# A change to a kernel

A Trainium2 kernel in Tile. Each change is traced through the code before it is run; then its result is given, and at the end why.

## The kernel

This version passes the check below. Parts that the changes do not touch are left out, as marked.

~~~python
from contextlib import ExitStack
import concourse.bass as bass
import concourse.tile as tile
from concourse import mybir
from concourse.bass import ds
from concourse.masks import make_identity
from concourse._compat import with_exitstack
F32 = mybir.dt.float32
I32 = mybir.dt.int32
BF16 = mybir.dt.bfloat16
AF = mybir.ActivationFunctionType
ALU = mybir.AluOpType
AX = mybir.AxisListType
ENG = mybir.EngineType
P = 128
D = 64
L = 3
T = 4
CH = T * P
BIG = 1.0e30
M_INIT = -1.0e20
NONE = 1.0e6
EPS = 1e-5
W = 32
BITS = 5
FAR = 2.0**100
GS = 4
LB = 4
FB = 6
KB = 8
PICKS = (1, 2)
LEAD = 4
# ... lines 33 to 52 left out
):
    nc = tc.nc
    N = out.shape[0]
    NB = x.shape[0] // P
    NC = dst.shape[0]
    GS = 4
    groups = [(g, min(GS, NB - g)) for g in range(0, NB, GS)]
    J = -(-NC * NB // P)
    const = ctx.enter_context(tc.tile_pool(name="const", bufs=1))
    dram = ctx.enter_context(tc.tile_pool(name="dram", bufs=1, space=bass.MemoryType.DRAM))
    state = ctx.enter_context(tc.tile_pool(name="state", bufs=1))
    psum = ctx.enter_context(tc.tile_pool(name="psum", bufs=2, space=bass.MemoryType.PSUM))
    def ps(tag):
        return psum.tile([P, 512], F32, tag=tag, name=f"ps_{tag}")
    ident = const.tile([P, P], F32, name="ident")
    make_identity(nc, ident)
    wcat = const.tile([D, L, 3 * D], F32, name="wcat")
    bcat = const.tile([P, L, 3 * D], F32, name="bcat")
# ... lines 71 to 74 left out
    wq = const.tile([D, L, D], F32, name="wq")
    nc.sync.dma_start(wq, Wq.rearrange("l i o -> i l o"))
    bqT = const.tile([D, L], F32, name="bqT")
    with nc.allow_non_contiguous_dma(reason="three columns"):
        nc.scalar.dma_start(bqT, bq.rearrange("l o -> o l"))
    we = const.tile([D, L, D], F32, name="we")
    nc.sync.dma_start(we, We.rearrange("l i o -> i l o"))
    ev = const.tile([P, L, D], F32, name="ev")
    nc.sync.dma_start(ev[D:P], We.rearrange("l i o -> i l o"))
    eq = const.tile([D, L, P], F32, name="eq")
# ... lines 85 to 90 left out
    gb = const.tile([P, L - 1, 2, D], F32, name="gb")
    nc.scalar.dma_start(gb[:, :, 0, :], gamma.partition_broadcast(P))
    nc.scalar.dma_start(gb[:, :, 1, :], beta.partition_broadcast(P))
    eps = const.tile([P, 1], F32, name="eps")
    nc.vector.memset(eps, EPS)
    src_sb = const.tile([P, NC * T], I32, name="src_sb")
    nc.scalar.dma_start(src_sb, src)
    y = state.tile([P, NB, D], F32, name="y")
    nc.sync.dma_start(y, x.rearrange("(b p) d -> p b d", p=P))
    sk = state.tile([P, NB, D], F32, name="sk")
    qq = state.tile([P, NB * P], F32, name="qq")
    acc = state.tile([P, NB * P], F32, name="acc")
    meta = state.tile([P, NB, 3], F32, name="meta")
    pairs = dram.tile([P * J, 2], I32, name="pairs")
    n_pairs = const.tile([1, 1], I32, name="n_pairs")
    with tc.tile_pool(name="plan", bufs=1) as plan:
        NK = -(-NC // P)
        rows = plan.tile([P, NK, CH], I32, name="rows")
        first = plan.tile([P, NK], F32, name="first")
        last = plan.tile([P, NK], F32, name="last")
# ... lines 111 to 118 left out
        base = plan.tile([P, NB], F32, name="base")
        nc.gpsimd.iota(base, pattern=[[P, NB]], base=0, channel_multiplier=0, allow_small_or_imprecise_dtypes=True)
        chunk = plan.tile([P, NK], F32, name="chunk")
        nc.gpsimd.iota(chunk, pattern=[[P, NK]], base=0, channel_multiplier=1, allow_small_or_imprecise_dtypes=True)
        c_lo = plan.tile([P, NK], F32, name="c_lo")
        nc.vector.tensor_scalar(c_lo, chunk, -NONE, None, ALU.add)
        c_hi = plan.tile([P, NK], F32, name="c_hi")
        nc.vector.tensor_scalar(c_hi, chunk, 1.0, None, ALU.add)
        p_lo, p_hi = ps("a"), ps("s")
        for k in range(NK):
            has = plan.tile([P, NB], F32, tag="has", bufs=2, name="has")
            nc.vector.tensor_scalar(has, base, first[:, k : k + 1], None, ALU.is_gt)
            nc.vector.scalar_tensor_tensor(has, base, last[:, k : k + 1], has, ALU.is_le, ALU.mult)
            for col, p in ((c_lo, p_lo), (c_hi, p_hi)):
                m = plan.tile([P, NB], F32, tag="m", bufs=4, name="m")
                nc.vector.tensor_scalar(m, has, col[:, k : k + 1], None, ALU.mult)
                nc.tensor.transpose(p[:NB, k * P : (k + 1) * P], m, ident)
        span = plan.tile([NB, 3], F32, name="span")
# ... lines 137 to 141 left out
        ones = plan.tile([NB, P], F32, name="ones")
        nc.vector.memset(ones, 1.0)
        spread = plan.tile([NB, 2, P], F32, name="spread")
        nc.vector.tensor_scalar(spread[:, 0, :], ones, span[:, 0:1], None, ALU.mult)
        nc.vector.tensor_scalar(spread[:, 1, :], ones, span[:, 2:3], None, ALU.mult)
        upto = plan.tile([NB, NB], F32, name="upto")
# ... lines 148 to 154 left out
        end = plan.tile([P, NB], F32, name="end")
        nc.vector.tensor_copy(end, p_end[:, :NB])
        shift = plan.tile([P, NB], F32, name="shift")
        nc.vector.tensor_copy(shift, p_first[:, :NB])
        step = plan.tile([P, NB], F32, name="step")
# ... lines 160 to 162 left out
        pair = plan.tile([P, J], F32, name="pair")
        nc.gpsimd.iota(pair, pattern=[[1, J]], base=0, channel_multiplier=J, allow_small_or_imprecise_dtypes=True)
        of_b = plan.tile([P, J], F32, name="of_b")
        nc.vector.memset(of_b, 0.0)
        of_c = plan.tile([P, J], F32, name="of_c")
        nc.vector.tensor_scalar(of_c, pair, shift[:, 0:1], None, ALU.add)
        for b in range(NB - 1):
            past = plan.tile([P, J], F32, tag="past", bufs=2, name="past")
# ... lines 171 to 173 left out
        both = plan.tile([P, J, 2], I32, name="both")
# ... lines 175 to 187 left out
    def norm(pool, t, i):
        stat = pool.tile([P, NB], F32, tag="stat", name="stat", bufs=2)
        sq = pool.tile([P, NB, D], F32, tag="sq", name="sq", bufs=1)
        nc.vector.tensor_reduce(stat, t, AX.X, ALU.add)
        nc.vector.tensor_scalar(stat, stat, 1.0 / D, None, ALU.mult)
        nc.vector.tensor_tensor(t, t, stat.unsqueeze(2).to_broadcast([P, NB, D]), ALU.subtract)
        nc.scalar.activation(sq, t, AF.Square)
        var = pool.tile([P, NB], F32, tag="stat", name="var", bufs=2)
        nc.vector.tensor_reduce(var, sq, AX.X, ALU.add)
        nc.scalar.activation(var, var, AF.Sqrt, bias=eps, scale=1.0 / D)
        nc.vector.reciprocal(var, var)
        nc.vector.tensor_tensor(t, t, var.unsqueeze(2).to_broadcast([P, NB, D]), ALU.mult)
        if i is not None:
            for k, op in ((0, ALU.mult), (1, ALU.add)):
                nc.vector.tensor_tensor(t, t, gb[:, i, k : k + 1, :].to_broadcast([P, NB, D]), op)
    for layer in range(L):
        table = dram.tile([NB * P, 2 * D], F32, name=f"table{layer}")
        with tc.tile_pool(name=f"node{layer}", bufs=2) as work:
            for g, n in groups:
# ... lines 207 to 209 left out
                xT = work.tile([D, GS * P], F32, name="xT")
# ... lines 211 to 213 left out
                qT = work.tile([D, GS * P], F32, name="qT")
# ... lines 215 to 218 left out
                kv = work.tile([P, GS, 2 * D], F32, name="kv")
# ... lines 220 to 237 left out
        with tc.tile_pool(name=f"ahead{layer}", bufs=1) as ahead, tc.tile_pool(name=f"edge{layer}", bufs=2) as work:
# ... lines 239 to 246 left out
                feat = pipe.intermediate_tile([P, T, 3 * D], F32, name="feat")
# ... lines 248 to 260 left out
            def attend(pipe, iv, loaded):
# ... lines 262 to 269 left out
                cur = work.tile([P, 3], F32, name="cur", bufs=3)
                nc.vector.tensor_copy(cur, meta[:, ds(b, 1), :])
                q = work.tile([P, P], F32, name="q", bufs=3)
# ... lines 273 to 276 left out
                featT = work.tile([P, CH], F32, name="featT")
# ... lines 278 to 280 left out
                score = work.tile([P, CH], F32, name="score")
                nc.vector.tensor_scalar(score, to, cur[:, 0:1], -BIG, ALU.not_equal, ALU.mult)
                new = work.tile([P, 2], F32, name="new", bufs=3)
# ... lines 284 to 293 left out
                neg = work.tile([P, 1], F32, name="neg", bufs=3)
                nc.vector.tensor_scalar(neg, new[:, 0:1], -1.0, None, ALU.mult)
                keep = work.tile([P, 1], F32, name="keep", bufs=3)
                nc.scalar.activation(keep, cur[:, 1:2], AF.Exp, bias=neg)
                total_p = work.tile([P, 1], F32, name="total_p", bufs=3)
                prob = work.tile([P, CH], F32, name="prob")
# ... lines 300 to 303 left out
                probT = work.tile([P, CH], F32, name="probT")
                nc.vector.tensor_copy(probT, p_t)
                p_g = ps("g")
                for t in range(T):
                    vals = feat[:, t, :].rearrange("p (a d) -> p a d", d=D)[:, 0:3:2, :]
                    nc.tensor.matmul(
                        p_g[:, :P], probT[:, t * P : (t + 1) * P], vals, start=(t == 0), stop=(t == T - 1)
                    )
                nc.vector.scalar_tensor_tensor(
                    acc[:, ds(b * P, P)], acc[:, ds(b * P, P)], keep, p_g[:, :P], ALU.mult, ALU.add
                )
                nc.vector.scalar_tensor_tensor(new[:, 1:2], cur[:, 2:3], keep, total_p, ALU.mult, ALU.add)
                nc.vector.tensor_copy(meta[:, ds(b, 1), 1:3], new)
            tc.For_i_pipelined([load, attend], 0, total, pool=ahead, unroll=8)
        with tc.tile_pool(name=f"post{layer}", bufs=2) as work:
            inv = work.tile([P, NB], F32, name="inv", bufs=1)
            nc.vector.tensor_scalar(inv, meta[:, :, 2], 1.0e-30, None, ALU.max)
            nc.vector.reciprocal(inv, inv)
            for g, n in groups:
                w = work.tile([P, GS, P], F32, name="w")
                nc.vector.tensor_tensor(
                    w[:, :n, :],
                    acc[:, g * P : (g + n) * P].rearrange("p (j c) -> p j c", c=P),
                    inv[:, g : g + n].unsqueeze(2).to_broadcast([P, n, P]),
                    ALU.mult,
                )
                pt = ps("a")
                for j in range(n):
                    nc.tensor.transpose(pt[:, j * P : (j + 1) * P], w[:, j, :], ident)
                wT = work.tile([P, GS * P], F32, name="wT")
                nc.scalar.copy(wT[:, : n * P], pt[:, : n * P])
                po = ps("g")
                for j in range(n):
                    nc.tensor.matmul(
                        po[:, j * D : (j + 1) * D], wT[:, j * P : (j + 1) * P], ev[:, layer, :], start=True, stop=True
                    )
                nc.vector.tensor_tensor(
                    y[:, g : g + n, :],
                    po[:, : n * D].rearrange("p (j d) -> p j d", d=D),
                    sk[:, g : g + n, :],
                    ALU.add,
                )
# ... lines 346 to 348 left out
    with tc.tile_pool(name="end", bufs=1) as work:
        x0 = work.tile([P, NB, D], F32, name="x0")
        nc.sync.dma_start(x0, x.rearrange("(b p) d -> p b d", p=P))
        top = work.tile([P, NB], F32, name="top")
        nc.vector.tensor_reduce(top, y, AX.X, ALU.max)
        nc.vector.tensor_tensor(y, y, top.unsqueeze(2).to_broadcast([P, NB, D]), ALU.subtract)
        ex = work.tile([P, NB, D], F32, name="ex")
        nc.scalar.activation(ex, y, AF.Exp)
        lse = work.tile([P, NB], F32, name="lse")
        nc.vector.tensor_reduce(lse, ex, AX.X, ALU.add)
        nc.scalar.activation(lse, lse, AF.Ln)
        nc.vector.tensor_tensor(y, y, lse.unsqueeze(2).to_broadcast([P, NB, D]), ALU.subtract)
        nc.vector.tensor_tensor(y, y, x0, ALU.add)
        norm(work, y, None)
# ... lines 363 to 387 left out
):
    nc = tc.nc
    N = out.shape[0]
    NB = x.shape[0] // P
    NC = dst.shape[0]
    NK = -(-NC // P)
    R = P + 2
    end = max(0, NB - 2)
    groups = [(g, min(GS, end - g)) for g in range(0, end, GS)] + [(end, NB - end)]
    done = []
    for g, n in groups:
        f = min(1.0, (g + n) * P / N)
        slack = 1.0 + 6.0 * (NC * CH * f * (1.0 - f)) ** 0.5 / CH
        done.append(min(NC, int(-(-f * NC // 1) + slack)))
    done[-1] = NC
    batches = [(c, min(LB, NC - c)) for c in range(0, NC, LB)]
    units = list(batches)
    if units[-1][1] > 1:
        c, m = units.pop()
        units += [(c, m - 1), (c + m - 1, 1)]
    unit_of = [(u, j) for u, (c, m) in enumerate(units) for j in range(m)]
    const = ctx.enter_context(tc.tile_pool(name="const", bufs=1))
    dram = ctx.enter_context(tc.tile_pool(name="dram", bufs=1, space=bass.MemoryType.DRAM))
    state = ctx.enter_context(tc.tile_pool(name="state", bufs=1))
    psum = ctx.enter_context(tc.tile_pool(name="psum", bufs=2, space=bass.MemoryType.PSUM))
    inputs = ctx.enter_context(tc.tile_pool(name="inputs", bufs=2))
    picks = ctx.enter_context(tc.tile_pool(name="picks", bufs=2))
    feats = ctx.enter_context(tc.tile_pool(name="feats", bufs=FB))
    tos = ctx.enter_context(tc.tile_pool(name="tos", bufs=3))
    turns = ctx.enter_context(tc.tile_pool(name="turns", bufs=1))
    ahead = ctx.enter_context(tc.tile_pool(name="ahead", bufs=3))
    work = ctx.enter_context(tc.tile_pool(name="work", bufs=2))
    small = ctx.enter_context(tc.tile_pool(name="small", bufs=3))
    nodes = ctx.enter_context(tc.tile_pool(name="nodes", bufs=2))
    def ps(tag):
        return psum.tile([P, 512], F32, tag=tag, name=f"ps_{tag}", bufs={"a": 3, "x": 2}.get(tag, 1))
    xins = [inputs.tile([P, NB, D], F32, name="xin")]
    start = inputs.tile([P, NB, D], F32, name="xin").rearrange("p b d -> p (b d)")
    MOST = max(PICKS)
    def picked(layer, k):
        return PICKS[k % len(PICKS)] if batches[k][1] == LB and (layer or k >= LEAD) else 0
    xts = [x] + [dram.tile([NB * P, D], F32, name=f"x{i}") for i in range(1, L)]
    HEAD = FB * LB * T
    src_a = const.tile([P, HEAD], I32, name="src_a")
    nc.sync.dma_start(src_a, src[:, :HEAD])
    src_b = const.tile([P, NC * T], I32, name="src_b")
    loaded = {}
    def fetch(layer, k):
        c0, m = batches[k]
        feat = feats.tile([P, LB, T, 2 * D], F32, name="feat")
        nc.sync.dma_start(
            feat[:, :m, :, D:].rearrange("p c t d -> p (c t) d"),
            ea[c0 : c0 + m].rearrange("c (t p) d -> p (c t) d", p=P),
        )
        loaded[layer, k] = feat
    def gather(layer, k):
        c0, m = batches[k]
        feat = loaded[layer, k]
        index = src_a if (c0 + m) * T <= HEAD else src_b
        for c in range(m):
            for t in range(T):
                if m == LB and c * T + t >= LB * T - picked(layer, k):
                    continue
                i = (c0 + c) * T + t
                nc.gpsimd.indirect_dma_start(
                    out=feat[:, c, t, :D],
                    out_offset=None,
                    in_=xts[layer][:, :],
                    in_offset=bass.IndirectOffsetOnAxis(ap=index[:, i : i + 1], axis=0),
                )
    ident = const.tile([P, P], F32, name="ident")
    make_identity(nc, ident)
    count = const.tile([P, 1], F32, name="count")
# ... lines 461 to 463 left out
    for k in range(NK):
        n = min(P, NC - k * P)
        nc.sync.dma_start(rows[k][:n, :], dst[k * P : k * P + n, :])
    ke = const.tile([D, 2, L, D], F32, name="ke")
    nc.scalar.dma_start(ke[:, 0], Wk.rearrange("l i o -> i l o"))
    nc.scalar.dma_start(ke[:, 1], We.rearrange("l i o -> i l o"))
    wq = const.tile([D, L, D], F32, name="wq")
    nc.scalar.dma_start(wq, Wq.rearrange("l i o -> i l o"))
    bqT = const.tile([D, L], F32, name="bqT")
    bkT = const.tile([D, L], F32, name="bkT")
# ... lines 474 to 476 left out
    ws = const.tile([D, L, D + 1], F32, name="ws")
    nc.scalar.dma_start(ws[:, :, :D], Ws.rearrange("l i o -> i l o"))
    sb = const.tile([P, L, D + 1], F32, name="sb")
    nc.scalar.dma_start(sb[:, :, :D], bs.partition_broadcast(P))
    def rows_of(g, n):
        y = nodes.tile([P, GS, D], F32, name="xr")[:, :n]
        nc.sync.dma_start(y, x[g * P : (g + n) * P, :].rearrange("(j p) d -> p j d", p=P))
        return y
    def enter(b0, b1):
        nc.sync.dma_start(xins[0][:, b0:b1], x[b0 * P : b1 * P, :].rearrange("(j p) d -> p j d", p=P))
# ... lines 487 to 493 left out
    spans = dram.tile([NK * P, 2], F32, name="spans")
    places = dram.tile([NC, BITS + 1, CH], BF16, name="places")
    base = const.tile([1, NC], I32, name="base")
    ends = turns.tile([1, NC, 2], F32, name="ends")
    span = const.tile([P, NK, 2], F32, name="span")
    tables = [dram.tile([(NB + 1) * P, R], F32, name=f"part{h}") for h in range(2)]
    empty = const.tile([P, R], F32, name="empty")
    qq = dram.tile([P, (NB + 1) * P], F32, name="qq")
    sk = state.tile([P, NB, D + 1], F32, name="sk")
    eps = const.tile([P, 1], F32, name="eps")
    def locate(k):
        n = min(P, NC - k * P)
        place = turns.tile([P, CH], F32, name="place")
        nc.vector.tensor_scalar(place[:n], rows[k][:n], float(N), span[:n, k, 0:1], ALU.min, ALU.subtract)
        bits = turns.tile([P, BITS + 1, CH], BF16, name="bits")
        nc.vector.memset(bits[:, BITS, :], 1.0)
        for b in reversed(range(BITS)):
            nc.vector.tensor_scalar(bits[:n, b, :], place[:n], 2.0**b, None, ALU.is_ge)
            if b:
                nc.vector.scalar_tensor_tensor(place[:n], bits[:n, b, :], -(2.0**b), place[:n], ALU.mult, ALU.add)
            yield
        nc.sync.dma_start(places[k * P : k * P + n], bits[:n])
    own = const.tile([P, 1], F32, name="own")
    nc.vector.tensor_copy(own, count)
    bit = const.tile([P, BITS + 1], F32, name="bit")
    for b in (6, 5) + tuple(reversed(range(BITS))):
        h = bit[:, min(b, BITS) : min(b, BITS) + 1]
        nc.vector.tensor_scalar(h, own, 2.0**b, None, ALU.is_ge)
        nc.vector.scalar_tensor_tensor(own, h, -(2.0**b), own, ALU.mult, ALU.add)
# ... lines 523 to 525 left out
    code = const.tile([P, LB * (BITS + 1)], F32, name="code")
    nc.vector.memset(code, 0.0)
    for j in range(LB):
        nc.vector.tensor_copy(
            code[j * W : (j + 1) * W, j * (BITS + 1) : (j + 1) * (BITS + 1)], bit[j * W : (j + 1) * W, :]
        )
    pc = ps("a")
    nc.tensor.transpose(pc[: LB * (BITS + 1), :P], code, ident)
    codeT = const.tile([LB * (BITS + 1), P], BF16, name="codeT")
    nc.vector.tensor_scalar(codeT, pc[: LB * (BITS + 1), :P], FAR, None, ALU.mult)
    nc.vector.memset(eps, EPS)
    nc.vector.memset(empty, 0.0)
    nc.vector.memset(empty[:, P : P + 1], -M_INIT)
    nc.vector.memset(span, 0.0)
    for k in range(NK):
        n = min(P, NC - k * P)
        nc.vector.tensor_reduce(span[:n, k, 0:1], rows[k][:n, :], AX.X, ALU.min)
        nc.vector.tensor_reduce(span[:n, k, 1:2], rows[k][:n, :], AX.X, ALU.max)
    nc.vector.tensor_scalar(span, span, float(N), None, ALU.min)
    nc.scalar.dma_start(qq[:, NB * P :], empty[:, :P])
    nc.sync.dma_start(spans.rearrange("(k p) two -> p k two", p=P), span)
# ... lines 547 to 549 left out
    eq = const.tile([D, L, P], F32, name="eq")
    def widen(i):
        pw = ps("a")
        for h in range(2):
            nc.tensor.transpose(pw[:D, h * D : (h + 1) * D], ke[:, h, i, :], ident[:D, :D])
        nc.vector.tensor_copy(eq[:, i, :], pw[:D, :P])
        nc.tensor.transpose(pw[:D, P : P + D], wq[:, i, :], ident[:D, :D])
        wqT = turns.tile([D, D], F32, name="wqT")
        nc.vector.tensor_copy(wqT, pw[:D, P : P + D])
        nc.tensor.matmul(pw[:D, P + D : P + D + 1], wqT, bkT[:, i : i + 1], start=True, stop=True)
        nc.tensor.matmul(
            pw[:, P + D + 1 : P + D + 2],
            bqT[:, i : i + 1].to_broadcast([D, P]),
            bkT[:, i : i + 1],
            start=True,
            stop=True,
        )
        nc.vector.tensor_scalar(ws[:, i, D:], pw[:D, P + D : P + D + 1], D**-0.5, None, ALU.mult)
        nc.vector.tensor_scalar(sb[:, i, D:], pw[:, P + D + 1 : P + D + 2], D**-0.5, None, ALU.mult)
    def judge():
        for _ in range(8):
            yield
        first, last = ends[:, :, 0], ends[:, :, 1]
        need = start[0:1, NK * CH : NK * CH + NC]
        nc.vector.memset(need, 0.0)
        for (g, n), c in zip(groups, done):
            if c < NC:
                nc.vector.memset(need[:, c:], float((g + n) * P))
                yield
        have = start[0:1, NK * CH + NC : NK * CH + 2 * NC]
        nc.vector.memset(have, float((GS - 1) * P))
        for k in range(2, len(groups) + 1):
            nodes_ready = (groups[k][0] - 1) * P if k < len(groups) else NB * P
            nc.vector.memset(have[:, 6 + k :], float(nodes_ready))
            yield
        odd = turns.tile([1, 4, NC], BF16, name="odd")
        nc.vector.memset(odd, 0.0)
        nc.vector.tensor_tensor(odd[:, 0, :], last, first, ALU.subtract)
        nc.vector.tensor_scalar(odd[:, 0, :], odd[:, 0, :], float(W), None, ALU.is_ge)
        yield
        if NC > 2:
            nc.vector.tensor_tensor(odd[:, 1, : NC - 2], last[:, : NC - 2], first[:, 2:], ALU.is_ge)
        nc.vector.tensor_tensor(odd[:, 2, :], need, first, ALU.is_gt)
        yield
        nc.vector.tensor_tensor(odd[:, 3, :], first, have, ALU.is_gt)
        worst = turns.tile([1, 1], F32, name="worst")
        nc.vector.tensor_reduce(worst, odd.rearrange("o k c -> o (k c)"), AX.X, ALU.max)
        nc.vector.tensor_copy(irregular, worst)
    ve = const.tile([P, L, D], F32, name="ve")
    bvb = const.tile([P, L, D], F32, name="bvb")
    gb = const.tile([P, L - 1, 2, D], F32, name="gb")
    NT = NC // LB
    NH = -(-NB // KB)
    steps = [P * 2**b for b in range((NB - 1).bit_length())]
    LOW = KB.bit_length() - 1
    assert NT <= P
    keyT = const.tile([NT, MOST * P], F32, name="keyT")
    which = const.tile([P, MOST, NT, KB], BF16, name="which")
    rank = const.tile([P, NH], F32, name="rank")
    nc.gpsimd.iota(rank, pattern=[[P, NH]], base=0, channel_multiplier=1, allow_small_or_imprecise_dtypes=True)
    def keys():
        nc.scalar.dma_start(src_b, src)
        yield
        key = turns.tile([P, MOST, NT], F32, name="key")
        low = turns.tile([P, MOST, NT], F32, name="low")
        h = turns.tile([P, 2, MOST, NT], F32, name="bits_of")
        tiles = src_b[:, : NT * LB * T].rearrange("p (k t) -> p t k", t=LB * T)
        nc.vector.tensor_copy(key, tiles[:, LB * T - MOST :, :])
        nc.vector.memset(low, 0.0)
        for b in reversed(range(len(steps))):
            nc.vector.tensor_scalar(h[:, 0], key, float(steps[b]), None, ALU.is_ge)
            nc.vector.scalar_tensor_tensor(key, h[:, 0], -float(steps[b]), key, ALU.mult, ALU.add)
            if b < LOW:
                nc.vector.scalar_tensor_tensor(low, h[:, 0], 2.0**b, low, ALU.mult, ALU.add)
            elif b == len(steps) - 1:
                nc.vector.tensor_scalar(h[:, 1], h[:, 0], float(steps[b - LOW]), None, ALU.mult)
            else:
                nc.vector.scalar_tensor_tensor(h[:, 1], h[:, 0], float(steps[b - LOW]), h[:, 1], ALU.mult, ALU.add)
            yield
        if len(steps) > LOW:
            nc.vector.tensor_tensor(key, key, h[:, 1], ALU.add)
        for b in range(KB):
            nc.vector.tensor_scalar(which[:, :, :, b], low, float(b), None, ALU.is_equal)
        yield
        pt = ps("p")
        for s in range(MOST):
            nc.tensor.transpose(pt[:NT, s * P : (s + 1) * P], key[:, s, :], ident)
        nc.vector.tensor_copy(keyT, pt[:NT, : MOST * P])
    hots = {}
    def aim(layer, k):
        if k >= len(batches) or not picked(layer, k):
            return
        n = picked(layer, k) * P
        pk = ps("p")[:, :n]
        nc.tensor.matmul(
            pk, ident[:NT, k : k + 1].to_broadcast([NT, P]), keyT[:, MOST * P - n :], start=True, stop=True
        )
        hot = picks.tile([P, NH, MOST * P], F32, name="hot")
        for h in reversed(range(NH)):
            nc.vector.tensor_scalar(hot[:, h, :n], pk, rank[:, h : h + 1], None, ALU.is_equal)
        hots[layer, k] = hot
    def pick(layer, k):
        if k >= len(batches) or not picked(layer, k):
            return
        hot = hots.pop((layer, k))
        n = picked(layer, k)
        for s in range(n):
            px = ps("x").rearrange("p (b d) -> p b d", b=KB)
            for h in range(NH):
                b0, b1 = h * KB, min((h + 1) * KB, NB)
                nc.tensor.matmul(
                    px[:, : b1 - b0, :].rearrange("p b d -> p (b d)"),
# ... lines 662 to 666 left out
                if h == NH // 2:
                    yield
            rows = picks.tile([P, KB, D], F32, name="rows_of_b", bufs=1)
            nc.vector.tensor_tensor(
                rows, px, which[:, MOST - n + s, k, :].unsqueeze(2).to_broadcast([P, KB, D]), ALU.mult
            )
            nc.vector.tensor_reduce(
                loaded[layer, k][:, LB - 1, T - n + s, :D], rows.rearrange("p b d -> p d b"), AX.X, ALU.add
            )
            yield
    def late():
        for g, n in groups + [(NB, 1)]:
            for h in range(2):
                nc.scalar.dma_start(
                    tables[h][g * P : (g + n) * P, :].rearrange("(b p) c -> p b c", p=P),
                    empty.unsqueeze(1).to_broadcast([P, n, R]),
                )
            if g == 0:
# ... lines 685 to 689 left out
            elif g // GS < L:
                widen(g // GS)
            yield
        for k in range(1, NK):
            yield from locate(k)
    def project(layer, g, n, y):
        pt = ps("a")
        for j in range(n):
            nc.tensor.transpose(pt[:D, j * P : (j + 1) * P], y[:, j, :], ident)
        xT = nodes.tile([D, GS * P], F32, name="xT")
        nc.vector.tensor_copy(xT[:, : n * P], pt[:D, : n * P])
        yield
        pq = ps("a")
        nc.tensor.matmul(pq[:D, : n * P], wq[:, layer, :], xT[:, : n * P], start=True, stop=True)
        qT = nodes.tile([D, GS * P], F32, name="qT")
        nc.scalar.activation(qT[:, : n * P], pq[:D, : n * P], AF.Identity, bias=bqT[:, layer : layer + 1])
        pk = ps("g")[:, : n * (D + 1)].rearrange("p (j c) -> p j c", j=n)
        for j in range(n):
            nc.tensor.matmul(pk[:, j, :], xT[:, j * P : (j + 1) * P], ws[:, layer, :], start=True, stop=True)
        pe = ps("p")
        nc.tensor.matmul(pe[:, : n * P], eq[:, layer, :], qT[:, : n * P], start=True, stop=True)
        qs = nodes.tile([P, GS * P], F32, name="qs")
        nc.scalar.activation(qs[:, : n * P], pe[:, : n * P], AF.Copy, scale=D**-0.5)
        nc.sync.dma_start(qq[:, g * P : (g + n) * P], qs[:, : n * P])
        nc.vector.tensor_tensor(
            sk[:, g : g + n, :], pk, sb[:, layer : layer + 1, :].to_broadcast([P, n, D + 1]), ALU.add
        )
    def begin(g, n):
        yield from project(0, g, n, xins[0][:, g : g + n])
    def norm(t, n, i):
        stat = small.tile([P, GS, nc.vector.BN_STATS_DIM], F32, name="stat")
        mv = small.tile([P, GS, nc.vector.BN_AGGR_DIM], F32, name="mv")
        for j in range(n):
            nc.vector.bn_stats(out=stat[:, j, :], in_=t[:, j, :])
        for j in range(n):
            nc.vector.bn_aggr(out=mv[:, j, :], in_=stat[:, j, :])
        dev = small.tile([P, GS], F32, name="dev")[:, :n]
        nc.scalar.activation(dev, mv[:, :n, 1], AF.Sqrt, bias=eps)
        yield
        nc.vector.reciprocal(dev, dev)
        for j in range(n):
            nc.vector.tensor_scalar(
                t[:, j, :], t[:, j, :], mv[:, j, 0:1], dev[:, j : j + 1], ALU.subtract, ALU.mult
            )
        if i is not None:
            for k, op in ((0, ALU.mult), (1, ALU.add)):
                nc.vector.tensor_tensor(t, t, gb[:, i, k : k + 1, :].to_broadcast([P, n, D]), op)
    def finish(layer, g, n):
        at_end = g + n == NB
        both = nodes.tile([P, 2, GS, R], F32, name="both")
        for h in range(2):
            nc.sync.dma_start(
                both[:, h, :n, :], tables[h][g * P : (g + n) * P, :].rearrange("(j p) c -> p j c", p=P)
            )
        xr = rows_of(g, n) if layer == L - 1 else None
        yield
        mm = small.tile([P, 2, GS], F32, name="mm")[:, :, :n]
        qb = sk[:, g : g + n, D].unsqueeze(1).to_broadcast([P, 2, n])
        nc.vector.tensor_tensor(mm, qb, both[:, :, :n, P], ALU.subtract)
        top = small.tile([P, GS], F32, name="top")[:, :n]
        nc.vector.tensor_tensor(top, mm[:, 0], mm[:, 1], ALU.max)
        nc.vector.tensor_tensor(mm, mm, top.unsqueeze(1).to_broadcast([P, 2, n]), ALU.subtract)
        nc.scalar.activation(mm, mm, AF.Exp)
        if at_end and layer < L - 1:
            nc.scalar.preload_act_table(AF.Sqrt)
        yield
        w = nodes.tile([P, 2, GS, P], F32, name="w", bufs=1)
        nc.vector.tensor_tensor(
            w[:, :, :n, :], both[:, :, :n, :P], mm.unsqueeze(3).to_broadcast([P, 2, n, P]), ALU.mult
        )
        nc.vector.tensor_tensor(w[:, 0, :n], w[:, 0, :n], w[:, 1, :n], ALU.add)
        yield
        pt = ps("a")
        for j in range(n):
            nc.tensor.transpose(pt[:, j * P : (j + 1) * P], w[:, 0, j, :], ident)
        wT = nodes.tile([P, GS * P], F32, name="wT")
        nc.scalar.copy(wT[:, : n * P], pt[:, : n * P])
        el = small.tile([P, 2, GS], F32, name="el")[:, :, :n]
        nc.vector.tensor_tensor(el, mm, both[:, :, :n, P + 1], ALU.mult)
        inv = small.tile([P, GS], F32, name="inv")
        has = small.tile([P, GS], F32, name="has")[:, :n]
# ... lines 771 to 774 left out
        vb = nodes.tile([P, GS, D], F32, name="vb")[:, :n]
        nc.vector.tensor_tensor(
            vb,
            bvb[:, layer : layer + 1, :].to_broadcast([P, n, D]),
            has.unsqueeze(2).to_broadcast([P, n, D]),
            ALU.mult,
        )
        nc.vector.tensor_tensor(vb, vb, sk[:, g : g + n, :D], ALU.add)
        yield
        po = ps("g")[:, : n * D].rearrange("p (j d) -> p j d", d=D)
        for j in range(n):
            nc.tensor.matmul(po[:, j, :], wT[:, j * P : (j + 1) * P], ve[:, layer, :], start=True, stop=True)
        if layer < L - 1:
            if g == 0:
                xins.append(inputs.tile([P, NB, D], F32, name="xin"))
            y = xins[layer + 1][:, g : g + n]
        else:
            y = nodes.tile([P, GS, D], F32, name="y")[:, :n]
# ... lines 793 to 797 left out
        if layer < L - 1:
            yield from norm(y, n, layer)
            nc.sync.dma_start(
                xts[layer + 1][g * P : (g + n) * P, :].rearrange("(j p) d -> p j d", p=P), y
            )
            written.add((layer, g))
            yield
            yield from project(layer + 1, g, n, y)
            return
        top = small.tile([P, GS], F32, name="high")[:, :n]
        nc.vector.tensor_reduce(top, y, AX.X, ALU.max)
        nc.vector.tensor_tensor(y, y, top.unsqueeze(2).to_broadcast([P, n, D]), ALU.subtract)
        ex = nodes.tile([P, GS, D], F32, name="ex")[:, :n]
        nc.scalar.activation(ex, y, AF.Exp)
        if at_end:
            nc.scalar.preload_act_table(AF.Ln)
        nc.vector.tensor_tensor(y, y, xr, ALU.add)
        yield
        lse = small.tile([P, GS], F32, name="lse")
        nc.vector.tensor_reduce(lse[:, :n], ex, AX.X, ALU.add)
        nc.scalar.activation(lse[:, :n], lse[:, :n], AF.Ln)
        if at_end:
            nc.scalar.preload_act_table(AF.Sqrt)
        yield
        for j in range(n):
            nc.vector.tensor_scalar(y[:, j, :], y[:, j, :], lse[:, j : j + 1], None, ALU.subtract)
        yield from norm(y, n, None)
        full = min(n, N // P - g)
        if full:
            nc.sync.dma_start(out[g * P : (g + full) * P, :].rearrange("(j p) d -> p j d", p=P), y[:, :full])
        if full < n:
            nc.sync.dma_start(out[(g + full) * P :, :], y[: N - (g + full) * P, full, :])
    active = []
    written = set()
    def advance():
        for g in list(active):
            if next(g, active) is active:
                active.remove(g)
    class Unit:
        def __init__(self, layer, c, m):
            self.layer, self.c, self.m = layer, c, m
            self.b = []
            self.featT = []
            self.q = ahead.tile([P, LB, W], F32, name="q")
            self.to = tos.tile([LB * (BITS + 1), CH], BF16, name="to")
            nc.sync.dma_start(
                self.to[: m * (BITS + 1), :], places[c : c + m].rearrange("c b e -> (c b) e")
            )
        def ask(self, j):
            c = self.c + j
            b = nc.values_load(
                base[0:1, c : c + 1],
                engines=(ENG.SP,),
                min_val=0,
                max_val=NB * P,
                skip_runtime_bounds_check_because="the least of a chunk's nodes, NB*128 at most",
            )
            self.b.append(b)
            nc.sync.dma_start(self.q[:, j, :], qq[:, ds(b, W)])
        def feat(self, j):
            c = self.c + j
            return loaded[self.layer, c // LB][:, c % LB]
        def turn(self, j):
            featT = work.tile([P, CH], F32, name="featT", bufs=LB + 2)
            self.featT.append(featT)
            pt = ps("a")
            for t in range(T):
                nc.tensor.transpose(pt[:, t * P : (t + 1) * P], self.feat(j)[:, t, :], ident)
            nc.scalar.copy(featT, pt)
        def scores(self):
            k, n = self.m * (BITS + 1), self.m * W
            self.p_s = ps("s")
            nc.tensor.matmul(self.p_s[:n], codeT[:k, :n], self.to[:k, :], start=True, stop=False)
            for j in range(self.m):
                nc.tensor.matmul(
                    self.p_s[j * W : (j + 1) * W, :], self.q[:, j, :], self.featT[j], start=False, stop=True
                )
            self.part = work.tile([P, R], F32, name="part", bufs=4)
            top = small.tile([P, 1], F32, name="most")
            nc.vector.tensor_reduce(top[:n], self.p_s[:n], AX.X, ALU.max)
            neg = self.part[:n, P : P + 1]
            nc.vector.tensor_scalar(neg, top[:n], -1.0, -M_INIT, ALU.mult, ALU.min)
            self.prob = work.tile([P, CH], F32, name="prob")
            nc.scalar.activation(
                self.prob[:n], self.p_s[:n], AF.Exp, bias=neg, accum_out=self.part[:n, P + 1 : P + 2]
            )
        def weights(self):
            n = self.m * W
            p_t = ps("p").rearrange("p (t n) -> p t n", t=T)
            for t in range(T):
                nc.tensor.transpose(p_t[:, t, :n], self.prob[:n, t * P : (t + 1) * P], ident[:n, :n])
            self.probT = work.tile([P, T, P], F32, name="probT")
            nc.vector.tensor_copy(self.probT[:, :, :n], p_t[:, :, :n])
        def sums(self):
            p_g = ps("g")
            for t in range(T):
                for j in range(self.m):
                    nc.tensor.matmul(
                        p_g[j * W : (j + 1) * W, :P],
                        self.probT[:, t, j * W : (j + 1) * W],
                        self.feat(j)[:, t, :],
                        start=(t == 0),
                        stop=(t == T - 1),
                    )
            n = self.m * W
            nc.scalar.copy(self.part[:n, :P], p_g[:n, :P])
        def store(self):
            for j, b in enumerate(self.b):
                nc.sync.dma_start(
                    tables[(self.c + j) % 2][ds(b, W), :], self.part[j * W : (j + 1) * W, :]
                )
    widen(0)
    first = begin(*groups[0])
    next(first)
    rest = locate(0)
    next(rest), next(rest)
    next(first, None)
    next(rest), next(rest)
    for _ in first:
        pass
    for _ in rest:
        pass
    nc.vector.tensor_copy(base, ends[:, :, 0])
    active.append(begin(*groups[1]))
    active.append(keys())
    active.append(late())
    active.append(judge())
    advance()
    waiting = [begin(g, n) for g, n in groups[2:]]
    chunks = {}
    NU = len(units)
    CLOSE = NU - 5
    def ask(layer, u):
        if u < NU:
            chunks[layer, u] = Unit(layer, *units[u])
            for j in range(units[u][1]):
                chunks[layer, u].ask(j)
    def room(layer, k):
        if k < len(batches):
            fetch(layer, k)
            gather(layer, k)
        elif layer + 1 < L and k - len(batches) < FB:
            fetch(layer + 1, k - len(batches))
    class Line:
        def __init__(self, layer):
            self.layer = layer
            self.todo = list(zip(done, groups))
            self.scored = self.weighed = self.summed = self.stored = 0
        def sums(self, to):
            for u in range(self.summed, to):
                chunks[self.layer, u].sums()
                if units[u][1] == LB or u == NU - 1:
                    room(self.layer, u + FB if units[u][1] == LB else len(batches) - 1 + FB)
                self.summed = u + 1
        def weights(self, to):
            for u in range(self.weighed, to):
                chunks[self.layer, u].weights()
                self.weighed = u + 1
        def scores(self, to):
            for u in range(self.scored, to):
                chunks[self.layer, u].scores()
                self.scored = u + 1
        def store(self):
            for u in range(self.stored, self.summed):
                chunks[self.layer, u].store()
                self.stored = u + 1
            ended = sum(units[self.stored - 1]) if self.stored else 0
            while self.todo and self.todo[0][0] <= ended:
                active.append(finish(self.layer, *self.todo.pop(0)[1]))
    def step(n=1):
        for _ in range(n):
            if waiting:
                active.append(waiting.pop(0))
            advance()
    ask(0, 0)
    for layer in range(L):
        line = Line(layer)
        if picked(layer, 0):
            assert all((layer - 1, g) in written for g, n in groups)
            aim(layer, 0)
            for _ in pick(layer, 0):
                pass
        aim(layer, 1)
        for u in range(NU - 2):
            close = u >= CLOSE
            this = chunks[layer, u]
            picking = pick(layer, u + 1)
            line.sums(u - 2)
            line.weights(u - 1)
            line.scores(u)
            this.turn(0)
            step(1 + close)
            ask(layer, u + 1)
            next(picking, None)
            aim(layer, u + 2)
            this.turn(1)
            line.store()
            step(1 + close)
            next(picking, None)
            if close:
                line.sums(u - 1)
                line.weights(u)
            this.turn(2)
            line.store()
            step(1 + close)
            next(picking, None)
            next(picking, None)
            if close:
                line.sums(u)
            line.store()
            assert next(picking, None) is None
            this.turn(3)
            step(1 + close)
        ask(layer, NU - 1)
        rest, last = chunks[layer, NU - 2], chunks[layer, NU - 1]
        line.scores(NU - 2)
        if layer + 1 < L:
            ask(layer + 1, 0)
        rest.turn(0)
        line.weights(NU - 2)
        step(2)
        for j in range(1, rest.m):
            rest.turn(j)
        line.sums(NU - 2)
        line.store()
        step(2)
        line.scores(NU - 1)
        line.weights(NU - 1)
        step(2)
        last.turn(0)
        line.scores(NU)
        line.sums(NU - 1)
        line.store()
        line.weights(NU)
        line.sums(NU)
        line.store()
        while active:
            advance()
        if layer + 1 < L:
            assert all((layer, g) in written for g, n in groups)
            for k in range(FB):
                if (layer + 1, k) not in loaded:
                    fetch(layer + 1, k)
                gather(layer + 1, k)
def kernel_body(tc: tile.TileContext, *args):
    nc = tc.nc
    with tc.tile_pool(name="flag", bufs=1) as pool:
        irregular = pool.tile([1, 1], I32, name="irregular")
        with tc.manual_schedule(engines={ENG.PE, ENG.DVE, ENG.Activation, ENG.SP, ENG.Pool}):
            main_path(tc, *args, irregular)
        flag = nc.values_load(irregular[0:1, 0:1], min_val=0, max_val=1, skip_runtime_bounds_check_because="a comparison")
        with tc.If(flag > 0):
            general_path(tc, *args)
_W = ["Wq", "bq", "Wk", "bk", "Wv", "bv", "We", "Ws", "bs", "ln_gamma", "ln_beta"]
def kernel(**inputs):
# ... lines 1053 to 1056 left out
    N, E = x.shape[0], src.shape[0]
    NP, NC = -(-N // P) * P, -(-E // CH)
    EP = NC * CH
# ... lines 1060 to 1071 left out
    args = [nc.dram_tensor(n, a.shape, mybir.dt.from_np(a.dtype), kind="ExternalInput").ap() for n, a in arrays.items()]
    args.append(nc.dram_tensor("out_0", (N, D), F32, kind="ExternalOutput").ap())
# ... lines 1074 to 1078 left out
~~~

## The check

Each version is built for the chip and then run in the instruction-level simulator with its race detector on. The run must end, and the outputs must be finite and agree with the reference within bounds. A version can fail by a data race, a semaphore race, a deadlock, NaN or inf, wrong values, a read of memory that it has not written, or a refusal by the build. The simulator fills memory that was never written with NaN and refuses most reads of bytes that still belong to an earlier tile. Tile gives a tile its slot at its first write; tiles of one tag take their slots in the order in which the code first writes them, while other ready work may be reordered; a deadlock over slots is found when the kernel is built.

## Change 1, to the kernel above

~~~diff
--- before.py
+++ after.py
@@ -580,7 +580,7 @@
         nc.vector.memset(have, float((GS - 1) * P))
         for k in range(2, len(groups) + 1):
             nodes_ready = (groups[k][0] - 1) * P if k < len(groups) else NB * P
-            nc.vector.memset(have[:, 6 + k :], float(nodes_ready))
+            nc.vector.memset(have[:, 7 + k :], float(nodes_ready))
             yield
         odd = turns.tile([1, 4, NC], BF16, name="odd")
         nc.vector.memset(odd, 0.0)
@@ -706,6 +706,7 @@
         pk = ps("g")[:, : n * (D + 1)].rearrange("p (j c) -> p j c", j=n)
         for j in range(n):
             nc.tensor.matmul(pk[:, j, :], xT[:, j * P : (j + 1) * P], ws[:, layer, :], start=True, stop=True)
+        yield
         pe = ps("p")
         nc.tensor.matmul(pe[:, : n * P], eq[:, layer, :], qT[:, : n * P], start=True, stop=True)
         qs = nodes.tile([P, GS * P], F32, name="qs")
@@ -828,11 +829,13 @@
         if full < n:
             nc.sync.dma_start(out[(g + full) * P :, :], y[: N - (g + full) * P, full, :])
     active = []
+    ending = []
     written = set()
-    def advance():
-        for g in list(active):
-            if next(g, active) is active:
-                active.remove(g)
+    def advance(those=None):
+        those = active if those is None else those
+        for g in list(those):
+            if next(g, those) is those:
+                those.remove(g)
     class Unit:
         def __init__(self, layer, c, m):
             self.layer, self.c, self.m = layer, c, m
@@ -872,14 +875,14 @@
                 nc.tensor.matmul(
                     self.p_s[j * W : (j + 1) * W, :], self.q[:, j, :], self.featT[j], start=False, stop=True
                 )
-            self.part = work.tile([P, R], F32, name="part", bufs=4)
+            self.part = work.tile([P, 2, R], F32, name="part", bufs=4)
             top = small.tile([P, 1], F32, name="most")
             nc.vector.tensor_reduce(top[:n], self.p_s[:n], AX.X, ALU.max)
-            neg = self.part[:n, P : P + 1]
+            neg = self.part[:n, 0, P : P + 1]
             nc.vector.tensor_scalar(neg, top[:n], -1.0, -M_INIT, ALU.mult, ALU.min)
             self.prob = work.tile([P, CH], F32, name="prob")
             nc.scalar.activation(
-                self.prob[:n], self.p_s[:n], AF.Exp, bias=neg, accum_out=self.part[:n, P + 1 : P + 2]
+                self.prob[:n], self.p_s[:n], AF.Exp, bias=neg, accum_out=self.part[:n, 0, P + 1 : P + 2]
             )
         def weights(self):
             n = self.m * W
@@ -888,23 +891,28 @@
                 nc.tensor.transpose(p_t[:, t, :n], self.prob[:n, t * P : (t + 1) * P], ident[:n, :n])
             self.probT = work.tile([P, T, P], F32, name="probT")
             nc.vector.tensor_copy(self.probT[:, :, :n], p_t[:, :, :n])
+            nc.vector.tensor_copy(self.part[:n, 1, P:], self.part[:n, 0, P:])
         def sums(self):
-            p_g = ps("g")
+            p_g = ps("g")[:, : 2 * P].rearrange("p (h c) -> p h c", h=2)
+            n = self.m * W
+            c = self.c % LB
+            batch = loaded[self.layer, self.c // LB]
             for t in range(T):
-                for j in range(self.m):
+                for j in range(0, self.m, 2):
+                    w = min(2, self.m - j)
                     nc.tensor.matmul(
-                        p_g[j * W : (j + 1) * W, :P],
-                        self.probT[:, t, j * W : (j + 1) * W],
-                        self.feat(j)[:, t, :],
+                        p_g[j * W : (j + w) * W, :w, :],
+                        self.probT[:, t, j * W : (j + w) * W],
+                        batch[:, c + j : c + j + w, t, :],
                         start=(t == 0),
                         stop=(t == T - 1),
                     )
-            n = self.m * W
-            nc.scalar.copy(self.part[:n, :P], p_g[:n, :P])
+            w = min(2, self.m)
+            nc.scalar.copy(self.part[:n, :w, :P], p_g[:n, :w, :])
         def store(self):
             for j, b in enumerate(self.b):
                 nc.sync.dma_start(
-                    tables[(self.c + j) % 2][ds(b, W), :], self.part[j * W : (j + 1) * W, :]
+                    tables[(self.c + j) % 2][ds(b, W), :], self.part[j * W : (j + 1) * W, j % 2, :]
                 )
     widen(0)
     first = begin(*groups[0])
@@ -963,12 +971,16 @@
                 self.stored = u + 1
             ended = sum(units[self.stored - 1]) if self.stored else 0
             while self.todo and self.todo[0][0] <= ended:
-                active.append(finish(self.layer, *self.todo.pop(0)[1]))
+                ending.append(finish(self.layer, *self.todo.pop(0)[1]))
     def step(n=1):
         for _ in range(n):
             if waiting:
                 active.append(waiting.pop(0))
             advance()
+    def close_up(n=1):
+        step(n)
+        for _ in range(n):
+            advance(ending)
     ask(0, 0)
     for layer in range(L):
         line = Line(layer)
@@ -986,20 +998,20 @@
             line.weights(u - 1)
             line.scores(u)
             this.turn(0)
-            step(1 + close)
+            close_up(2) if close else close_up()
             ask(layer, u + 1)
             next(picking, None)
             aim(layer, u + 2)
             this.turn(1)
             line.store()
-            step(1 + close)
+            close_up(2) if close else step()
             next(picking, None)
             if close:
                 line.sums(u - 1)
                 line.weights(u)
             this.turn(2)
             line.store()
-            step(1 + close)
+            close_up(2) if close else step()
             next(picking, None)
             next(picking, None)
             if close:
@@ -1007,7 +1019,7 @@
             line.store()
             assert next(picking, None) is None
             this.turn(3)
-            step(1 + close)
+            close_up(2) if close else step()
         ask(layer, NU - 1)
         rest, last = chunks[layer, NU - 2], chunks[layer, NU - 1]
         line.scores(NU - 2)
@@ -1015,15 +1027,15 @@
             ask(layer + 1, 0)
         rest.turn(0)
         line.weights(NU - 2)
-        step(2)
+        close_up(2)
         for j in range(1, rest.m):
             rest.turn(j)
         line.sums(NU - 2)
         line.store()
-        step(2)
+        close_up(2)
         line.scores(NU - 1)
         line.weights(NU - 1)
-        step(2)
+        close_up(2)
         last.turn(0)
         line.scores(NU)
         line.sums(NU - 1)
@@ -1031,8 +1043,8 @@
         line.weights(NU)
         line.sums(NU)
         line.store()
-        while active:
-            advance()
+        while active or ending:
+            close_up()
         if layer + 1 < L:
             assert all((layer, g) in written for g, n in groups)
             for k in range(FB):
~~~

### Trace

1. The hunks, in order.
- `judge`: `have[:, 6 + k :]` becomes `7 + k`. It touches `start` row 0 and the `irregular` flag.
- `project`: a new `yield` sits between the matmuls into `pk = ps("g")` and the VectorE add that reads `pk`.
- A list `ending` is added, and `advance` takes a list.
- `scores`: `part` grows to `[P, 2, R]`; `neg` and `accum_out` move to plane 0.
- `weights`: a new copy of columns `P:` from plane 0 to plane 1.
- `sums`: chunks are taken in pairs, `p_g` is viewed as `[P, 2, P]`, and the evacuation covers `:w` planes.
- `store`: reads plane `j % 2`.
- `finish` generators go to `ending`; `close_up` advances both lists.
- Main loop: outside `close`, `ending` advances once per unit instead of four times.

2. `have`. Group `k` (from 2) starts at step k-1. It now issues its `qq` store at step k+1, one step later than before, and the bound moves one chunk later to match. Each value of `have` stays equal or drops, so `first > have` is raised more readily and never less. A raised flag runs `general_path`, which is unchanged. Closed.

3. Slots of tag `g`. `ps` gives `bufs={"a": 3, "x": 2}.get(tag, 1)`, so `g` has one slot. The banks add up as a 3 + x 2 + s, p, g 1 each = 8, unchanged. Three printed places write a `g` tile: `pk` in `project`, `po` in `finish`, `p_g` in `sums`. The only reader of `pk` is `nc.vector.tensor_tensor(sk[:, g : g + n, :], pk, sb..., ALU.add)`. Before the change it followed the matmuls with no `yield` between them. Now the slot is held across a `yield`. Question: is another `g` tile first written in that gap?

4. The `begin` generators in layer 0. In one `advance`, the older generator runs first. At step s, group s-1 issues its read of `pk`, and then group s writes its own `pk`. That order is consistent. The opening sequence also holds: `next(first)`, then `next(first, None)` writes `pk`, `locate` issues only VectorE work, and `for _ in first` issues the read. `line.sums(u - 2)` first does work at u = 3, after 12 steps, so only a group 12 or later could collide here. The count of groups is not printed.

5. The `finish` generators for layers 0 and 1. The stages by printed `yield` are:
- 1: loads of `both`.
- 2: `mm`.
- 3: `w`.
- 4: `wT`, `vb`.
- 5: `po` and the start of `norm`.
- 6: the end of `norm` and the store.
- 7: the transposes of `project`.
- 8: the `pk` matmuls.
- 9: `pe`, `qs` and the add that reads `pk`.

Lines 771 to 774 and 793 to 797 are left out. Outside `close`, the only advance of `ending` is `close_up()` after `this.turn(0)`. Stage 8 is therefore issued in unit u and stage 9 in unit u+1, a whole unit apart.

6. What lies between them in code order, at the top of unit u+1:
- `line.sums(u - 1)`: TensorE matmuls into a new `p_g`, tag `g`.
- `line.weights(u)`: TensorE transposes into `p_t`, then `nc.vector.tensor_copy(self.probT..., p_t...)`.
- `line.scores(u + 1)`: matmuls into `p_s`, then `nc.vector.tensor_reduce(top[:n], self.p_s[:n], ...)`.
- `close_up()`: stage 9, with the add that reads `pk`.

7. The waits. The first `p_g` matmul needs the one `g` slot, which frees only after the add of stage 9. `main_path` is traced under `tc.manual_schedule(engines={ENG.PE, ENG.DVE, ...})`, whose name puts the order on these engines in the hands of the code. The Trainium skill, in "PSUM — Partial Sum Buffer", states that the VectorE queue is strict FIFO and that matmuls start and complete in program order. In that order the add stands behind the `probT` copy. The copy waits for the transposes of `weights`, and the transposes stand behind the blocked `p_g` matmul. The cycle is: matmul, slot, add, copy, transpose, matmul. It opens if the add is lifted ahead of the copy. The add's own inputs (`pk`, `sb`) are ready by then, so that doubt is real.

8. The cycle does not need a long stretch outside `close`. In the first unit with `close`, `close_up(2)` after `turn(1)` is followed by `line.sums(u - 1)` and `line.weights(u)`, so a generator that stops after stage 8 there meets the same three instructions. A younger `finish` three stages behind also writes `po` into `g` in the same `advance` in which the older one wrote `pk`. Its `norm` work on VectorE, which acts on `y`, is then issued before the older add; the lines between `po` and `y` are left out. Each layer below the last has one `finish` per group, so there are many chances.

9. Paired matmuls with m = 4. j = 0 writes partitions 0 to 63 and j = 2 writes partitions 64 to 127, each 2 × 128 = 256 fp32 columns, inside one bank. The stationary operand is `[128, 64]`. The moving operand `batch[:, c + j : c + j + w, t, :]` steps only along the free axis. The two groups use disjoint quadrants, and that same page states that groups in different quadrants of a bank are independent, so `start=(t == 0)` is sound for both. Chunk j's own product lies at partitions `j*W` onward, plane `j % 2`, which is what `store` reads.

10. Columns `P:` of plane 1. `scores` writes both columns of plane 0, `weights` copies them for `:n`, and `store` runs only up to `self.summed`, which trails `weighed`. Those bytes are written before they are read. The copy starts at partition 0 on both sides.

11. Short units. The last batch is split into m-1 and 1.
- m = 1: one plane is written and one is read.
- m = 2: 64 partitions, both planes written.
- m = 3: j = 2 has w = 1 and writes `p_g[64:96, :1, :]` only, but the evacuation has `w = min(2, self.m)` = 2 and reads `p_g[:96, :2, :]`. Plane 1 of partitions 64 to 95 was never written in this tile.

A unit with m = 3 arises when NC is a multiple of 4. NC is formed in `kernel` from shapes that are not printed, so this fault is possible, not certain. It would show at run time near the end of layer 0.

12. Space. `part` grows by 130 × 4 = 520 bytes in each of 4 slots; the total cannot be formed. The final `while active or ending` drains both lists, so the `written` assertion after it holds.

13. Weighing. The `g` slot held across the new `yield` gives a cycle in code order on TensorE and VectorE. A deadlock over slots is found at build, ahead of anything in the run. The unwritten read of step 11 ranks second: it needs the build to succeed and NC to be a multiple of 4. A pass needs both the cycle to open and no unit of three chunks. The forecast is a deadlock reported when the kernel is built.

Verdict before the run: it deadlocks (chance of passing: 17 in 100).

### Result

The version deadlocked.

~~~text
DeadlockException: Deadlock detected!
Tile feat_1097 (needed by I-1101, InstDMACopy from kernel.py::452) is waiting for a slot of tag 'feat' (without tag= or offset=, a tile's tag is its name) of pool 'feats' (bufs=6); all of that tag's slots are held by feat_132, feat_182, feat_233, feat_283, feat_333, feat_380.
Tile ps_g_1087 (needed by I-1088, InstMatmult from kernel.py::903) is waiting for a slot of tag 'g' of pool 'psum' (bufs=1); all of that tag's slots are held by ps_g_1084.
If the tiles on a line above must be live at the same time, raise bufs= for their tag or give some of them another tag.
  line 1086, in kernel: with tile.TileContext(nc) as tc:
~~~

## Trying a fix

Steps 4 and 7 found it: line 903's `p_g` matmul I-1088 needs ps_g_1087, while ps_g_1084 is a `pk` held across `project`'s new `yield`; feat_1097 waits behind it. The add must precede that `yield`. Step 11's unwritten plane for three chunks is mended too.

~~~diff
--- before.py
+++ after.py
@@ -707,4 +707,7 @@
         for j in range(n):
             nc.tensor.matmul(pk[:, j, :], xT[:, j * P : (j + 1) * P], ws[:, layer, :], start=True, stop=True)
+        nc.vector.tensor_tensor(
+            sk[:, g : g + n, :], pk, sb[:, layer : layer + 1, :].to_broadcast([P, n, D + 1]), ALU.add
+        )
         yield
         pe = ps("p")
@@ -713,7 +716,4 @@
         nc.scalar.activation(qs[:, : n * P], pe[:, : n * P], AF.Copy, scale=D**-0.5)
         nc.sync.dma_start(qq[:, g * P : (g + n) * P], qs[:, : n * P])
-        nc.vector.tensor_tensor(
-            sk[:, g : g + n, :], pk, sb[:, layer : layer + 1, :].to_broadcast([P, n, D + 1]), ALU.add
-        )
     def begin(g, n):
         yield from project(0, g, n, xins[0][:, g : g + n])
@@ -908,6 +908,9 @@
                         stop=(t == T - 1),
                     )
-            w = min(2, self.m)
-            nc.scalar.copy(self.part[:n, :w, :P], p_g[:n, :w, :])
+            full = self.m // 2 * 2 * W
+            if full:
+                nc.scalar.copy(self.part[:full, :, :P], p_g[:full, :, :])
+            if full < n:
+                nc.scalar.copy(self.part[full:n, 0, :P], p_g[full:n, 0, :])
         def store(self):
             for j, b in enumerate(self.b):
~~~

Every printed `pk` now meets its reader before a `yield`, so no `g` slot waits for a later stage; `qT` still crosses it in two slots, and the `qq` store keeps its step, so `have` stands. The evacuation now reads only written planes. Risks left are the slower `ending` list filling the two slots of `both` or `y`, the larger `part`, and left-out readers of `po`. A pass is more likely than not. Chance of passing: 80 in 100.

The patched version passed the check.

The run confirms that the slot deadlock is gone; the patched version was not run on a chip. The patch cures the fault. It gives up the gap between the `pk` matmuls and their add, while the `yield` before `pe` stays. The mended evacuation for three chunks was not tested alone, and whether such a unit occurs is not printed, so that hunk is unproven. No further printed place needs mending.

## Why change 1 failed

In a one-slot tag, the first write of the next tile waits for the last reader of the tile before it. When the engines run in order and that reader stands behind work that itself waits for that write, nothing can move. A reader that comes after the write in the code, but neither stands behind that write or such work nor needs its result, does no harm. `project` has its matmuls into `pk` and their add; before the change no `yield` stood between them, so no other generator and no `sums` could come in. The engines are in order here because `main_path` is traced under `tc.manual_schedule`, which lists them.

On a chip. The build stops while the instructions are being ordered, so no program exists and nothing reaches a chip.

The trace in hindsight. Steps 3, 4 and 7 decided it: the one slot held across the `yield`, the case of "a group 12 or later", and the cycle. Steps 5 to 8 built the cycle on `finish`, while the ids likely point to the first `sums`, at u = 3 in layer 0: the six `feat` tiles that hold the slots are the first six, and the two ids between ps_g_1084 and ps_g_1087 fit the two matmuls of the last group's `begin`. No `finish` can have reached `pk` by then, since that takes eight advances at one per unit.

Step 7 guessed the meaning of `manual_schedule` from its name; the deadlock indicates that the add was not lifted. Steps 5 and 8 rested partly on left-out lines of `finish`.

Step 11's evacuation with `w = min(2, self.m)` was never reached as a fault by a run. The patched version replaces it, so the pass does not show whether it mattered.

To carry over. When a `yield` is added to an interleaved generator in a manually ordered kernel, list each tile written before it and read after it. Then check, from the earliest caller of the generator onward, whether the tile held across the gap and the tiles of that tag first written in it need more slots than the tag has, and whether the late reader stands behind work that waits for one of them.
